# A change to a kernel

A Trainium2 kernel in raw Bass. Each change is traced through the code before it is run; then its result is given, and at the end why.

## The inputs

From the reference program:

~~~python
kernel_name = 'mk_adj_resnorm_d4_adj_r2_406b77'
~~~

The reference program's inputs, by name, type and shape:

~~~text
x: float32 [128, 128, 256]
adj: float32 [128, 128, 128]
nodemask: bool [128, 128]
L0_gnn_W_qkv: float32 [256, 1536]
L0_gnn_W_out: float32 [512, 256]
L0_gnn_b_out: float32 [256]
L1_gnn_W: float32 [256, 512]
L2_gnn_Wv: float32 [256, 256]
L2_gnn_bv: float32 [256]
L2_gnn_aw: float32 [512, 1]
L2_gnn_ab: float32 [1]
L2_gnn_Wk: float32 [3, 256, 256]
L2_gnn_bk: float32 [3, 256]
L3_gnn_W: float32 [256, 256]
L3_gnn_a: float32 [512, 1]
~~~

## The kernel

This version passes the check below. Parts that the changes do not touch are left out, as marked.

~~~python
from contextlib import ExitStack
import concourse.bass as bass
from concourse import mybir
F32 = mybir.dt.float32
BF16 = mybir.dt.bfloat16
F16 = mybir.dt.float16
U8 = mybir.dt.uint8
ALU = mybir.AluOpType
ACT = mybir.ActivationFunctionType
AX = mybir.AxisListType
B = 128
N = 128
D = 256
KT = D // 128
# ... lines 15 to 26 left out
def wait(eng, sem, count):
    if not isinstance(count, int) or count > 0:
        eng.wait_ge(sem, count)
class Chain:
# ... lines 31 to 39 left out
    def settle(self, count):
        self.eng.wait_ge(self.sem, count)
    def link(self, ins):
        self.settle(self.mark(ins))
# ... lines 44 to 52 left out
def program(nc, x, adj, adj_t, nodemask, w_qkv, w_out, b_out, w1_t, wv, bv, aw, ab, wk, bk, w3, a3, out):
    with ExitStack() as top:
        x_res = top.enter_context(nc.sbuf_tensor("x_res", [N, B, D], F32))
        ident = top.enter_context(nc.sbuf_tensor("ident", [128, 128], F32))
# ... lines 57 to 63 left out
def tools(nc, tag):
    ctx = ExitStack()
    def sb(name, shape, dt=F32):
        return ctx.enter_context(nc.sbuf_tensor(f"{tag}_{name}", shape, dt))
    def bank(name):
        return ctx.enter_context(nc.psum_tensor(f"{tag}_ps_{name}", [128, BANK], F32))
    return ctx, sb, bank
def layer0(nc, x_res, ident, consts, x, adj, nodemask, w_qkv, w_out, b_out):
# ... lines 72 to 74 left out
    ctx, sb, bank = tools(nc, "a")
    with ctx:
        w_raw = x_res[:, B - KT * 3 * INNER // D:B, :].rearrange("p g d -> p (g d)").rearrange("p (k c) -> p k c", k=KT)
# ... lines 78 to 93 left out
        xT_hi = sb("xT_hi", [128, KT, 2 * N], F16)
        xT_lo = sb("xT_lo", [128, KT, 2 * N], F16)
# ... lines 96 to 117 left out
        ps_score = [bank(f"score{i}") for i in range(2)]
        ps_probT, ps_ctx = bank("probT"), bank("ctx")
        ps_out = [bank(f"out{i}") for i in range(2)]
        ps_proj = [bank(f"proj{i}") for i in range(2)]
        sem = lambda name: ctx.enter_context(nc.semaphore(f"a_{name}"))
# ... lines 123 to 138 left out
        def there(t, r):
            return not isinstance(t, int) or 2 * t + r < GROUPS
        def copied(eng, m, chunk):
            who, k = COPY[chunk]
            wait(eng, projA if who == "A" else projD, PER[who] * m + k)
        block = nc.Block()
        with block:
            @block.sync
            def _(sp):
                cols = w_qkv.rearrange("(k p) (h i d) -> p k i h d", p=128, i=3, d=DH)
                for k in range(KT):
# ... lines 150 to 154 left out
                def load(t):
                    for p in range(2):
                        m = 2 * t + p
                        wait(sp, xb_done, m - 1)
                        wait(sp, proj_done, 7 * (m - 2) + 1)
                        sp.dma_start(x_in[p][:], x[bass.ds(2 * m, 2)].rearrange("g n d -> n g d")).then_inc(x_loaded[p], 16)
                        wait(sp, gate_done, m - 1)
# ... lines 162 to 165 left out
            def _(pool):
# ... lines 167 to 173 left out
                def add_bias(t, r):
# ... lines 175 to 178 left out
                    wait(pool, res_done, 2 * m - 2)
                    nc.gpsimd.tensor_tensor(xb[p][:], x_in[p][:], b_bc[:].unsqueeze(1).to_broadcast([N, 2, D]), ALU.add).then_inc(xb_done, 1)
                def prepare(t, r):
# ... lines 182 to 184 left out
                    wait(pool, attn, 4 * (m - 1))
                    steps_of_gate = [(e_adj[:], adj_in[p][:], ALU.add), (gate[p][:], mrow[:], ALU.mult)]
                    if isinstance(m, int) and m == 0:
                        pool.wait_ge(tables, 1)
                    for table, op in ((row_lambda, ALU.mult), (row_uniform, ALU.add)):
                        steps_of_gate.append((gate[p][:], table[:, bass.ds(2 * m, 2)].unsqueeze(2).to_broadcast([N, 2, N]), op))
                    for i, (in0, in1, op) in enumerate(steps_of_gate):
                        last = nc.gpsimd.tensor_tensor(gate[p][:], in0, in1, op)
# ... lines 193 to 195 left out
                def rstd_of(g, p):
                    wait(pool, var_done, g + 1)
                    nc.gpsimd.tensor_tensor(rstd[p][:], veps[p][:], minus_half[:], ALU.pow).then_inc(rstd_done, 1)
                def spread(t, r):
                    pool.wait_ge(x_most_done, 2 * t + r + 1)
                    nc.gpsimd.tensor_tensor(x_least[:], x_most[:], headroom[:], ALU.mult)
# ... lines 202 to 224 left out
            def _(act):
                def copy_chunk(t, r, chunk):
# ... lines 227 to 229 left out
                    if chunk == X:
                        act.wait_ge(scale_done, m + 1)
                        nc.scalar.mul(xT_hi[:].rearrange("p k n -> p (k n)"), src[:], x_inv[:]).then_inc(projA, 1)
                        return
                    if chunk == KB:
                        pairs = src[:].rearrange("p (c g n) -> p c g n", c=2, g=2)
                        nc.scalar.mul(kT[p][0:64, 2:4, :, 0, :], pairs[0:64], back[p][0:64, :])
                        nc.scalar.mul(kT[p][64:128, 2:4, :, 1, :], pairs[64:128], back[p][64:128, :]).then_inc(projA, 1)
# ... lines 238 to 243 left out
                    nc.scalar.mul(dst, src[:], back[p][:]).then_inc(projA, 1)
                def exp_adj(t, r):
                    m, p, k = group(t, r)
                    act.wait_ge(adj_loaded[p], 32 * (k + 1))
                    wait(act, gate_done, m)
                    nc.scalar.copy(mrow[:], mrow_in[p][:])
                    nc.scalar.activation(e_adj[:], adj_in[p][:], ACT.Exp, scale=-1.0).then_inc(e_done, 1)
                def exp_scores(u, p):
                    act.wait_ge(max_done, u + 1)
                    for h in range(UH):
                        last = nc.scalar.activation(prob[p][:, h, :], ps_score[p][:, h * N:(h + 1) * N], ACT.Exp,
                                                    bias=negmax[p][:, h:h + 1], scale=SCALE, accum_out=rowsum[p][:, h:h + 1])
# ... lines 256 to 281 left out
            def _(dve):
# ... lines 283 to 285 left out
                setup.link(nc.vector.tensor_scalar(neg_bf[:], mask_f[:], -1.0, BIG, ALU.add, ALU.mult))
# ... lines 287 to 291 left out
                nc.vector.tensor_scalar(row_lambda[:], ps_out[0][:, 0:B], LAMBDA, None, ALU.mult)
                nc.vector.tensor_scalar(row_uniform[:], ps_out[0][:, 0:B], -LAMBDA / N, LAMBDA / N, ALU.mult, ALU.add).then_inc(tables, 1)
# ... lines 294 to 302 left out
                def scale_of(t, r):
# ... lines 304 to 307 left out
                    nc.vector.tensor_scalar(back[p][:], x_scale[:], w.scale[:], None, ALU.mult).then_inc(scale_done, 1)
                def copy_x_lo(t, r):
# ... lines 310 to 312 left out
                    nc.vector.scalar_tensor_tensor(out=xT_lo[:].rearrange(flat), in0=ps_proj[(r + X) % 2][:], scalar=x_inv[:],
                                                   in1=xT_hi[:].rearrange(flat), op0=ALU.mult, op1=ALU.subtract).then_inc(projD, 1)
                def copy_ka(t, r):
# ... lines 316 to 318 left out
                    nc.vector.tensor_scalar(kT[p][0:64, 0:2, :, 0, :], src[0:64], back[p][0:64, :], None, ALU.mult)
                    nc.vector.tensor_scalar(kT[p][64:128, 0:2, :, 1, :], src[64:128], back[p][64:128, :], None, ALU.mult).then_inc(projD, 1)
# ... lines 321 to 323 left out
                def negated(u, p, found):
                    chain.settle(found)
                    nc.vector.tensor_scalar(negmax[p][:], top4[:], -SCALE, None, ALU.mult).then_inc(max_done, 1)
                def inverse(u, p):
                    dve.wait_ge(exp_done, u + 1)
                    return chain.mark(nc.vector.reciprocal(rinv[:], rowsum[p][:]))
                def factor(g, found):
                    chain.settle(found)
                    return chain.mark(nc.vector.tensor_scalar(rinv[:], rinv[:], row_lambda[:, bass.ds(g, 1)], None, ALU.mult))
                def weigh(p, gp, gg, found):
                    chain.settle(found)
                    for h in range(UH):
                        last = nc.vector.scalar_tensor_tensor(out=prob[p][:, h, :], in0=prob[p][:, h, :], scalar=rinv[:, h:h + 1],
                                                              in1=gate[gp][:, gg, :], op0=ALU.mult, op1=ALU.add)
                    last.then_inc(attn, 1)
                def residual(g, p, gg):
                    dve.wait_ge(out_done, g + 1)
                    nc.vector.tensor_tensor(y[gg][:], ps_out[gg][:, 0:D], xb[p][:, gg, :], ALU.add).then_inc(res_done, 1)
# ... lines 342 to 345 left out
                    nc.vector.tensor_scalar(veps[gg][:], mv[gg][:, 1:2], LN_EPS, None, ALU.add).then_inc(var_done, 1)
                def norm(g, gg):
                    dve.wait_ge(rstd_done, g + 1)
                    nc.vector.tensor_scalar(x_res[:, bass.ds(g, 1), :].rearrange("p a d -> p (a d)"), y[gg][:], mv[gg][:, 0:1], rstd[gg][:],
                                            ALU.subtract, ALU.mult).then_inc(ln_done, 1)
# ... lines 351 to 357 left out
                found = factor(0, inverse(0, 0))
# ... lines 359 to 365 left out
                def body(t):
                    chain.begin(t)
                    chain.at = chain.at + prologue
                    for r in range(2):
                        n = 2 * t + r
                        for u in range(4):
# ... lines 372 to 375 left out
                            if more:
                                found = inverse(unit + 1, (u + 1) % 2)
# ... lines 378 to 417 left out
            def _(pe):
# ... lines 419 to 421 left out
                def chunk(t, r, c):
                    m, p, k = group(t, r)
                    dst = ps_proj[(r + c) % 2]
                    if c < 2:
                        who, kth = COPY[c + 5]
                        wait(pe, projA if who == "A" else projD, PER[who] * (m - 1) + kth)
                    else:
                        copied(pe, m, c - 2)
                    if c == X:
                        pe.wait_ge(x_loaded[p], 16 * (k + 1))
                        for kt in range(KT):
                            for g in range(2):
                                last = nc.tensor.transpose(dst[:, (2 * kt + g) * N:(2 * kt + g + 1) * N],
                                                           x_in[p][:, g, kt * 128:(kt + 1) * 128], ident[:])
                    elif c in (V0, V1):
                        last = split_product(nc, dst[:], [[v[:, kt, (c - V0) * N:(c - V0 + 1) * N] for kt in range(KT)] for v in (xT_hi, xT_lo)],
                                             [[v[:, kt, 2 * INNER:3 * INNER] for kt in range(KT)] for v in (w.hi, w.lo)])
                    else:
# ... lines 440 to 442 left out
                        for i in range(2):
                            columns = slice(first + i * 128, first + (i + 1) * 128)
                            last = split_product(nc, dst[:, i * 2 * N:(i + 1) * 2 * N],
                                                 [[v[:, kt, columns] for kt in range(KT)] for v in (w.hi, w.lo)],
                                                 [[v[:, kt, :] for kt in range(KT)] for v in (xT_hi, xT_lo)])
                    last.then_inc(proj_done, 1)
                def score(t, r, u):
# ... lines 450 to 454 left out
                    wait(pe, exp_done, 4 * m + u - 1)
# ... lines 456 to 463 left out
                def turn(unit, u):
                    pe.wait_ge(attn, unit + 1)
                    wait(pe, turned_sb, unit)
# ... lines 467 to 476 left out
                def body(t):
                    for r in range(2):
                        n = 2 * t + r
                        for u in range(4):
# ... lines 481 to 491 left out
                            wait(pe, ctx_lo, unit)
                            wait(pe, ctx_hi, unit)
# ... lines 494 to 506 left out
                            if u % 2 == 0:
                                wait(pe, res_done, 2 * n + gg - 1)
# ... lines 509 to 515 left out
class Norm:
    def __init__(self, nc, sb, sem, consts):
# ... lines 518 to 524 left out
        self.shift = [sb(f"shift{p}", [N, 1]) for p in range(4)]
        self.y_done, self.var_done, self.rstd_done, self.ln_done = map(sem, "y_done var_done rstd_done ln_done".split())
    MARKS = 2
    def halves(self, dve, chain, g, r):
        dve.wait_ge(self.y_done, g + 1)
        return chain.mark(self.nc.vector.bn_stats(self.stats[r][:], self.y[r][:]))
    def whole(self, chain, r):
        return chain.mark(self.nc.vector.bn_aggr(self.mv[r][:], self.stats[r][:]))
    def variance(self, chain, r, found):
        chain.settle(found)
        self.nc.vector.tensor_scalar(self.veps[r][:], self.mv[r][:, 1:2], LN_EPS, None, ALU.add).then_inc(self.var_done, 1)
    def root(self, pool, g, r):
# ... lines 537 to 539 left out
        self.nc.gpsimd.tensor_tensor(self.shift[r][:], self.mv[r][:, 0:1], self.rstd[r][:], ALU.mult)
        pool.drain()
        self.nc.gpsimd.tensor_tensor(self.shift[r][:], self.shift[r][:], self.minus_one[:], ALU.mult).then_inc(self.rstd_done, 1)
    def result(self, act, dst, g, r):
        act.wait_ge(self.rstd_done, g + 1)
        self.nc.scalar.activation(dst, self.y[r][:], ACT.Identity, bias=self.shift[r][:], scale=self.rstd[r][:]).then_inc(self.ln_done, 1)
class Split:
    def __init__(self, sb, tag, columns, groups, raw=None):
        self.raw = sb(f"{tag}_raw", [128, KT, columns]) if raw is None else raw
        self.hi = sb(f"{tag}_hi", [128, KT, columns], F16)
        self.lo = sb(f"{tag}_lo", [128, KT, columns], F16)
# ... lines 551 to 553 left out
        self.scale = sb(f"{tag}_scale", [128, n])
        self.inverse = sb(f"{tag}_inverse", [128, n])
# ... lines 556 to 559 left out
    def spread(self, nc):
        return nc.gpsimd.partition_all_reduce(self.scale[:], self.most[:], 128, bass.bass_isa.ReduceOp.max)
    def divide(self, nc, link):
        link(nc.vector.tensor_scalar(self.scale[:], self.scale[:], HEADROOM, TINY, ALU.mult, ALU.max))
        link(nc.vector.reciprocal(self.inverse[:], self.scale[:]))
        for i, (a, b) in enumerate(self.groups):
            link(nc.vector.tensor_scalar(self.hi[:, :, a:b], self.raw[:, :, a:b], self.inverse[:, i:i + 1], None, ALU.mult))
            link(nc.vector.scalar_tensor_tensor(out=self.lo[:, :, a:b], in0=self.raw[:, :, a:b], scalar=self.inverse[:, i:i + 1],
                                                in1=self.hi[:, :, a:b], op0=ALU.mult, op1=ALU.subtract))
def split_product(nc, dst, left, right):
    passes = [(kt, a, b) for kt in range(KT) for a, b in ((0, 0), (0, 1), (1, 0))]
    for i, (kt, a, b) in enumerate(passes):
        last = nc.tensor.matmul(dst, left[a][kt], right[b][kt], start=i == 0, stop=i == len(passes) - 1)
    return last
def graph_of(x_res, g):
    return x_res[:, bass.ds(g, 1), :].rearrange("p a d -> p (a d)")
class Feed:
    def __init__(self, nc, sb, sem, bank, ident, x_res, adj_t):
# ... lines 578 to 580 left out
        self.hi = [sb(f"xT_hi{p}", [128, KT, 2 * N], F16) for p in range(2)]
        self.lo = [sb(f"xT_lo{p}", [128, KT, 2 * N], F16) for p in range(2)]
        self.ps = bank("x")
        self.turned, self.hi_done, self.lo_done = map(sem, "x_turned x_hi x_lo".split())
        self.x_loaded = [sem(f"x_loaded{p}") for p in range(2)]
        self.adj_loaded = [sem(f"adj_loaded{p}") for p in range(2)]
    def load(self, sp, adj_used, per_group, after=None):
        def body(t):
            for p in range(2):
                m = 2 * t + p
                wait(sp, self.turned, m - 1)
                sp.dma_start(self.x_in[p][:], self.x_res[:, bass.ds(2 * m, 2), :]).then_inc(self.x_loaded[p], 16)
                wait(sp, adj_used, per_group * (m - 1))
# ... lines 594 to 597 left out
    def transpose(self, pe, t, q):
        m, p, k = 2 * t + q, q % 2, t + q // 2
        pe.wait_ge(self.x_loaded[p], 16 * (k + 1))
        wait(pe, self.lo_done, m)
        for kt in range(KT):
            for g in range(2):
                last = self.nc.tensor.transpose(self.ps[:, (2 * kt + g) * N:(2 * kt + g + 1) * N],
                                                self.x_in[p][:, g, kt * 128:(kt + 1) * 128], self.ident[:])
        last.then_inc(self.turned, 1)
    def copy_hi(self, act, t, q):
        act.wait_ge(self.turned, 2 * t + q + 1)
        self.nc.scalar.copy(self.hi[q % 2][:].rearrange("p k n -> p (k n)"), self.ps[:]).then_inc(self.hi_done, 1)
    def copy_lo(self, dve, t, q):
        dve.wait_ge(self.hi_done, 2 * t + q + 1)
        flat = "p k n -> p (k n)"
        self.nc.vector.tensor_tensor(self.lo[q % 2][:].rearrange(flat), self.ps[:], self.hi[q % 2][:].rearrange(flat),
                                     ALU.subtract).then_inc(self.lo_done, 1)
    def graph(self, q, p):
        return [[w[q][:, kt, p * N:(p + 1) * N] for kt in range(KT)] for w in (self.hi, self.lo)]
def there(g):
    return not isinstance(g, int) or 0 <= g < B
def layer1(nc, x_res, ident, consts, adj_t, w1_t):
    DEG_EPS = 1e-6
    ctx, sb, bank = tools(nc, "b")
    with ctx:
        sem = lambda name: ctx.enter_context(nc.semaphore(f"b_{name}"))
# ... lines 624 to 628 left out
        ps_proj = [bank(f"proj{i}") for i in range(2)]
        ps_agg = [bank(f"agg{i}") for i in range(2)]
        w_loaded, w_most, w_spread, set_up, w_ready, proj_done, proj_sb, agg_done, z_done, dve_chain = map(
            sem, "w_loaded w_most w_spread set_up w_ready proj_done proj_sb agg_done z_done dve_chain".split())
        feed = Feed(nc, sb, sem, bank, ident, x_res, adj_t)
        ln = Norm(nc, sb, sem, consts)
        with nc.Block() as block:
            @block.sync
            def _(sp):
                halves = w1_t.rearrange("(h k p) o -> p k h o", h=2, p=128)
                for h in range(2):
                    sp.dma_start(w.raw[:, :, (1 - h) * D:(2 - h) * D], halves[:, :, h, :]).then_inc(w_loaded, 16)
                feed.load(sp, agg_done, 2)
            @block.gpsimd
            def _(pool):
                pool.wait_ge(w_most, 1)
                w.spread(nc).then_inc(w_spread, 1)
                def body(t):
                    for r in range(4):
                        g = 4 * t + r
                        if there(g - 1):
                            ln.root(pool, g - 1, (r - 1) % 4)
                steps(pool, B // 4, body)
                ln.root(pool, B - 1, 3)
            @block.scalar
            def _(act):
                feed.copy_hi(act, 0, 0)
                def body(t):
                    for r in range(4):
# ... lines 658 to 661 left out
                        wait(act, z_done, g - 1)
                        nc.scalar.mul(xw[r % 2][:, :, 0:D], ps_proj[r % 2][:].rearrange("p (h d) -> p h d", h=2), w.scale[:]).then_inc(proj_sb, 1)
                        if r % 2 == 0 and there(g + 2):
                            feed.copy_hi(act, t, r // 2 + 1)
                        if there(g - 3):
                            ln.result(act, graph_of(x_res, g - 3), g - 3, (r - 3) % 4)
                steps(act, B // 4, body)
                for r in range(1, 4):
                    ln.result(act, x_res[:, B - 4 + r, :], B - 4 + r, r)
                act.wait_ge(ln.ln_done, B)
            @block.vector
            def _(dve):
                dve.wait_ge(w_loaded, 32)
                w.magnitudes(nc).then_inc(w_most, 1)
                setup = Chain(dve, set_up)
                for p in range(2):
                    setup.link(nc.vector.memset(xw[p][:, :, D:D + 1], 1.0))
                dve.wait_ge(w_spread, 1)
                w.divide(nc, setup.link)
                nc.vector.memset(deg[:], 0.0).then_inc(w_ready, 1)
                feed.copy_lo(dve, 0, 0)
                feed.copy_lo(dve, 0, 1)
                chain = Chain(dve, dve_chain, per=4 * (2 + ln.MARKS), missing=ln.MARKS)
                def body(t):
                    chain.begin(t)
# ... lines 687 to 692 stand in the diff
                            halves = ln.halves(dve, chain, g - 1, last)
                        chain.settle(floor)
                        inverse = chain.mark(nc.vector.reciprocal(rdeg[:], deg[:]))
                        if stats:
                            chain.settle(halves)
                        chain.settle(inverse)
                        nc.vector.scalar_tensor_tensor(out=z[:], in0=ps_agg[p][:, 0:D], scalar=rdeg[:], in1=xw[p][:, 1, 0:D],
                                                       op0=ALU.mult, op1=ALU.add).then_inc(z_done, 1)
                        if stats:
                            whole = ln.whole(chain, last)
                        wait(dve, ln.ln_done, g - 3)
                        dve.wait_ge(z_done, g + 1)
                        nc.vector.scalar_tensor_tensor(out=ln.y[r][:], in0=z[:], scalar=0.0, in1=graph_of(x_res, g),
# ... lines 706 to 713 stand in the diff
                chain.begin(B // 4)
                chain.settle(ln.halves(dve, chain, B - 1, 3))
                nc.vector.memset(deg[:], 0.0)
                ln.variance(chain, 3, ln.whole(chain, 3))
            @block.tensor
            def _(pe):
                def aggregate(t, r):
                    g, p, q = 4 * t + r, r % 2, r // 2 % 2
                    pe.wait_ge(proj_sb, g + 1)
                    wait(pe, z_done, g - 1)
                    if p == 0:
                        pe.wait_ge(feed.adj_loaded[q], 16 * (t + 1))
                    nc.tensor.matmul(ps_agg[p][:, 0:D + 1], feed.adj_in[q][:, p, :], xw[p][:, 0, :], start=True, stop=True).then_inc(agg_done, 1)
                feed.transpose(pe, 0, 0)
                pe.wait_ge(w_ready, 1)
                def body(t):
                    for r in range(4):
                        g, p, q = 4 * t + r, r % 2, r // 2
                        if p == 0:
                            pe.wait_ge(feed.lo_done, 2 * t + q + 1)
                        wait(pe, proj_sb, g - 1)
                        split_product(nc, ps_proj[p][:], feed.graph(q, p), [[v[:, kt, :] for kt in range(KT)] for v in (w.hi, w.lo)]).then_inc(proj_done, 1)
                        if p == 0 and there(g + 2):
                            feed.transpose(pe, t, q + 1)
# ... lines 738 to 741 left out
def layer2(nc, x_res, ident, consts, adj_t, wv, bv, aw, ab, wk, bk):
# ... lines 743 to 745 left out
    ctx, sb, bank = tools(nc, "c")
    with ctx:
        sem = lambda name: ctx.enter_context(nc.semaphore(f"c_{name}"))
        S0 = K * D
        wa = Split(sb, "wa", D + 2, [(0, D), (D, D + 2)])
        wb = Split(sb, "wb", 2 * D, [(0, 2 * D)])
        wv_sb = sb("wv", [128, KT, D])
# ... lines 753 to 757 left out
        shift = sb("shift", [128, 2])
# ... lines 759 to 761 left out
        s_col = [sb(f"s_col{p}", [N, 2]) for p in range(2)]
        logit = sb("logit", [N, N])
# ... lines 764 to 770 left out
        ps_s, ps_ay, ps_az = bank("s"), bank("ay"), bank("az")
        ps_a = [bank(f"a{i}") for i in range(2)]
        ps_b = [bank(f"b{i}") for i in range(2)]
        w_loaded, w_most, w_spread, set_up, w_ready, dve_chain = map(sem, "w_loaded w_most w_spread set_up w_ready dve_chain".split())
        a_done, b_done, y2_sb, y01_sb, y0_biased, s_done, s_turned, logit_done, leaky_done, e_done, alpha_done = map(
            sem, "a_done b_done y2_sb y01_sb y0_biased s_done s_turned logit_done leaky_done e_done alpha_done".split())
        ay_done, z_done, az_done, h_done = map(sem, "ay_done z_done az_done h_done".split())
        feed = Feed(nc, sb, sem, bank, ident, x_res, adj_t)
        ln = Norm(nc, sb, sem, consts)
        WEIGHTS = 8 * 16
        with nc.Block() as block:
            @block.sync
            def _(sp):
                wk_v = wk.rearrange("c (k p) o -> c p k o", p=128)
                sp.dma_start(wa.raw[:, :, 0:D], wk_v[2]).then_inc(w_loaded, 16)
# ... lines 786 to 792 left out
                feed.load(sp, alpha_done, 2)
            @block.gpsimd
            def _(pool):
                pool.wait_ge(w_most, 1)
                wa.spread(nc)
                wb.spread(nc).then_inc(w_spread, 1)
                pool.wait_ge(w_ready, 1)
                def body(t):
                    for r in range(4):
                        g = 4 * t + r
                        pool.wait_ge(y01_sb, g + 1)
                        nc.gpsimd.tensor_tensor(y01[r][:, 0, :], y01[r][:, 0, :], b_sum[:], ALU.add).then_inc(y0_biased, 1)
                        if there(g - 4):
                            ln.root(pool, g - 4, r)
                steps(pool, B // 4, body)
                for r in range(4):
                    ln.root(pool, B - 4 + r, r)
            @block.scalar
            def _(act):
                feed.copy_hi(act, 0, 0)
                act.wait_ge(w_ready, 1)
                def body(t):
                    for r in range(4):
                        g = 4 * t + r
                        act.wait_ge(s_done, g + 1)
                        wait(act, ay_done, g - 1)
                        nc.scalar.mul(y2[r % 2][:, 0:D], ps_a[r % 2][:, 0:D], wa.scale[:, 0:1]).then_inc(y2_sb, 1)
                        act.wait_ge(b_done, g + 1)
                        wait(act, h_done, g - 3)
                        nc.scalar.mul(y01[r][:].rearrange("p c d -> p (c d)"), ps_b[r % 2][:], wb.scale[:]).then_inc(y01_sb, 1)
                        if r % 2 == 0 and there(g + 2):
                            feed.copy_hi(act, t, r // 2 + 1)
                        if there(g - 5):
                            ln.result(act, graph_of(x_res, g - 5), g - 5, (r - 5) % 4)
                        act.wait_ge(leaky_done, g + 1)
                        wait(act, alpha_done, g - 1)
                        nc.scalar.activation(e_leaky[r % 2][:], leaky[:], ACT.Exp).then_inc(e_done, 1)
                steps(act, B // 4, body, lead=2)
                for g in range(B - 5, B):
                    ln.result(act, x_res[:, g, :], g, g % 4)
                act.wait_ge(ln.ln_done, B)
            @block.vector
            def _(dve):
                dve.wait_ge(w_loaded, WEIGHTS)
                setup = Chain(dve, set_up)
                for c in range(2):
                    for k in range(KT):
                        setup.link(nc.vector.tensor_tensor(prod[:], wv_sb[:, k, :], aw_bc[:, c, :], ALU.mult))
                        setup.link(nc.vector.reduce_sum(wa.raw[:, k, D + c:D + c + 1], prod[:], AX.X))
                wa.magnitudes(nc)
                wb.magnitudes(nc).then_inc(w_most, 1)
                setup.link(nc.vector.tensor_tensor(prod[:], aw_bc[:, 0, :], aw_bc[:, 1, :], ALU.add))
                setup.link(nc.vector.tensor_tensor(prod[:], prod[:], bv_bc[:], ALU.mult))
                setup.link(nc.vector.reduce_sum(shift[:, 0:1], prod[:], AX.X))
                setup.link(nc.vector.tensor_tensor(shift[:, 0:1], shift[:, 0:1], ab_bc[:], ALU.add))
                setup.link(nc.vector.memset(shift[:, 1:2], 0.0))
                setup.link(nc.vector.tensor_tensor(b_sum[:], bk_bc[:, 0, :], bk_bc[:, 1, :], ALU.add))
                setup.link(nc.vector.tensor_tensor(b_sum[:], b_sum[:], bk_bc[:, 2, :], ALU.add))
                for p in range(2):
                    setup.link(nc.vector.memset(y2[p][:, D:D + 1], 1.0))
                dve.wait_ge(w_spread, 1)
                wa.divide(nc, setup.link)
                wb.divide(nc, setup.link)
                nc.vector.memset(row[:], 0.0).then_inc(w_ready, 1)
                feed.copy_lo(dve, 0, 0)
                chain = Chain(dve, dve_chain, per=4 * (2 + ln.MARKS), missing=2 * 2 + 4 * ln.MARKS)
                def body(t):
                    chain.begin(t)
                    for r in range(4):
                        slot(t, r)
                    if not (isinstance(t, int) and t > 0):
                        chain.end(t)
# ... lines 865 to 874 stand in the diff
                            dve.wait_ge(feed.adj_loaded[r1 // 2], 16 * ((t if r else t - 1) + 1))
                        nc.vector.tensor_tensor(alpha[r1][:], e_leaky[1 - p][:], feed.adj_in[r1 // 2][:, 1 - p, :], ALU.mult).then_inc(alpha_done, 1)
                    if there(g - 2):
                        dve.wait_ge(ay_done, g - 1)
                        floor = chain.mark(nc.vector.tensor_scalar(row[:], ps_ay[:, D:D + 1], SUM_EPS, None, ALU.add))
                    if there(g - 3):
                        dve.wait_ge(az_done, g - 2)
                        dve.wait_ge(y0_biased, g - 2)
                        nc.vector.scalar_tensor_tensor(out=h[:], in0=ps_az[:, 0:D], scalar=rrow[r3][:], in1=y01[r3][:, 0, :],
                                                       op0=ALU.mult, op1=ALU.add).then_inc(h_done, 1)
# ... lines 885 to 890 stand in the diff
                        chain.settle(inverse)
                        nc.vector.scalar_tensor_tensor(out=z[p][:], in0=ps_ay[:, 0:D], scalar=rrow[r2][:], in1=y01[r2][:, 1, :],
                                                       op0=ALU.mult, op1=ALU.add).then_inc(z_done, 1)
                    if new:
                        dve.wait_ge(s_turned, g + 1)
                        nc.vector.tensor_scalar(logit[:], ps_s[:, 0:N], s_col[p][:, 0:1], None, ALU.add).then_inc(logit_done, 1)
                    if there(g - 3):
                        if there(g - 4):
                            chain.settle(halves)
                        wait(dve, ln.ln_done, g - 6)
                        dve.wait_ge(h_done, g - 2)
                        nc.vector.scalar_tensor_tensor(out=ln.y[r3][:], in0=h[:], scalar=0.0, in1=graph_of(x_res, g - 3),
                                                       op0=ALU.max, op1=ALU.add).then_inc(ln.y_done, 1)
                    elif there(g - 4):
                        chain.settle(halves)
                        nc.vector.memset(row[:], 0.0)
                    if there(g - 4):
                        whole = ln.whole(chain, r4)
                    if new:
                        dve.wait_ge(logit_done, g + 1)
                        nc.vector.scalar_tensor_tensor(out=leaky[:], in0=logit[:], scalar=SLOPE, in1=logit[:],
                                                       op0=ALU.mult, op1=ALU.max).then_inc(leaky_done, 1)
                    if there(g - 4):
                        ln.variance(chain, r4, whole)
                    if new and p == 0 and there(g + 2):
                        feed.copy_lo(dve, t, r // 2 + 1)
                steps(dve, B // 4, body, lead=2)
                chain.begin(B // 4)
                for r in range(4):
                    slot(B // 4, r, new=False)
            @block.tensor
            def _(pe):
                feed.transpose(pe, 0, 0)
                pe.wait_ge(w_ready, 1)
                def product1(g, r):
                    pe.wait_ge(alpha_done, g + 1)
                    pe.wait_ge(y2_sb, g + 1)
                    wait(pe, z_done, g)
                    nc.tensor.matmul(ps_ay[:, 0:D + 1], alpha[r][:], y2[r % 2][:], start=True, stop=True).then_inc(ay_done, 1)
                def product2(g, r):
                    pe.wait_ge(z_done, g + 1)
                    wait(pe, h_done, g)
                    nc.tensor.matmul(ps_az[:, 0:D], alpha[r][:], z[r % 2][:], start=True, stop=True).then_inc(az_done, 1)
                def body(t):
                    for r in range(4):
                        g, p, q = 4 * t + r, r % 2, r // 2
                        if p == 0:
                            pe.wait_ge(feed.lo_done, 2 * t + q + 1)
                        wait(pe, y2_sb, g - 1)
                        split_product(nc, ps_a[p][:, 0:D + 2], feed.graph(q, p), [[v[:, kt, :] for kt in range(KT)] for v in (wa.hi, wa.lo)]).then_inc(a_done, 1)
                        wait(pe, y01_sb, g - 1)
                        split_product(nc, ps_b[p][:], feed.graph(q, p), [[v[:, kt, :] for kt in range(KT)] for v in (wb.hi, wb.lo)]).then_inc(b_done, 1)
                        if p == 0 and there(g + 2):
                            feed.transpose(pe, t, q + 1)
                        pe.wait_ge(s_done, g + 1)
                        wait(pe, logit_done, g)
                        nc.tensor.transpose(ps_s[:, 0:N], s_col[p][:, 1:2].to_broadcast([N, N]), ident[:]).then_inc(s_turned, 1)
# ... lines 948 to 955 left out
def layer3(nc, x_res, ident, consts, adj_t, w3, a3, out):
    SLOPE = 0.2
    NEG = -9000000000000000.0
    ctx, sb, bank = tools(nc, "d")
    with ctx:
        sem = lambda name: ctx.enter_context(nc.semaphore(f"d_{name}"))
# ... lines 962 to 964 left out
        s_col = [sb(f"s_col{p}", [N, 2]) for p in range(2)]
        penalty = [sb(f"penalty{p}", [N, 2, N]) for p in range(2)]
        logit = sb("logit", [N, N])
        leaky = [sb(f"leaky{p}", [N, N]) for p in range(2)]
        top1 = sb("top1", [N, 1])
        negmax = [sb(f"negmax{p}", [N, 1]) for p in range(2)]
        e_att = [sb(f"e_att{p}", [N, N]) for p in range(2)]
        e_sum = [sb(f"e_sum{p}", [N, 1]) for p in range(2)]
        r_sum = sb("r_sum", [N, 1])
        weight = [sb(f"weight{p}", [N, 1]) for p in range(2)]
        wh = [sb(f"wh{p}", [N, D]) for p in range(2)]
        minus1 = sb("minus1", [N, D])
        xm1 = [sb(f"xm1{p}", [N, D]) for p in range(4)]
        below = [sb(f"below{p}", [N, D]) for p in range(2)]
        e_h = [sb(f"e_h{p}", [N, D]) for p in range(2)]
# ... lines 980 to 986 stand in the diff
        w_done, s_done, s_turned, logit_done, max_done, e_done, weight_done, wh_sb, h_done, below_done, eh_done, pos_done, xm1_done, pen_done = map(
            sem, "w_done s_done s_turned logit_done max_done e_done weight_done wh_sb h_done below_done eh_done pos_done xm1_done pen_done".split())
        stored = [sem(f"stored{p}") for p in range(4)]
        feed = Feed(nc, sb, sem, bank, ident, x_res, adj_t)
        ln = Norm(nc, sb, sem, consts)
        with nc.Block() as block:
            @block.sync
            def _(sp):
                sp.dma_start(w.raw[:, :, 0:D], w3.rearrange("(k p) o -> p k o", p=128)).then_inc(w_loaded, 16)
                sp.dma_start(a_bc[:], a3.rearrange("(c o) a -> a c o", c=2).to_broadcast([128, 2, D])).then_inc(w_loaded, 16)
                feed.load(sp, pen_done, 1)
            @block.gpsimd
            def _(pool):
                nc.gpsimd.memset(minus1[:], -1.0).then_inc(minus_set, 1)
# ... lines 1001 to 1003 left out
                def store(g, r):
                    pool.wait_ge(eh_done, g + 1)
                    wait(pool, ln.ln_done, g - 3)
                    pool.wait_ge(pos_done, g + 1)
                    nc.gpsimd.tensor_tensor(ln.y[r][:], e_h[r % 2][:], pos[r % 2][:], ALU.add).then_inc(ln.y_done, 1)
                def slot(t, r, new=True):
                    g = 4 * t + r
                    if new:
                        wait(pool, pos_done, g - 3)
                        pool.wait_ge(minus_set, 1)
                        nc.gpsimd.tensor_tensor(xm1[r][:], graph_of(x_res, g), minus1[:], ALU.add).then_inc(xm1_done, 1)
                    if there(g - 2):
                        store(g - 2, (r - 2) % 4)
                    if there(g - 3):
                        ln.root(pool, g - 3, (r - 3) % 4)
                def body(t):
                    for r in range(4):
                        slot(t, r)
                steps(pool, B // 4, body, lead=2)
                for r in range(3):
                    slot(B // 4, r, new=False)
            @block.scalar
            def _(act):
                for r in range(4):
                    act.sem_inc(stored[r], 16)
# ... lines 1029 to 1040 stand in the diff
                        act.wait_ge(ln.ln_done, g - 4)
                        act.dma_start(out[bass.ds(g - 5, 1)].rearrange("a n d -> (a n) d"), o_sb[(r - 5) % 4][:]).then_inc(stored[(r - 5) % 4], 16)
                    if there(g - 4):
                        act.wait_ge(stored[r], 16 * t)
                        ln.result(act, o_sb[r][:], g - 4, r)
                    if there(g - 2):
                        act.wait_ge(below_done, g - 1)
                        wait(act, ln.y_done, g - 3)
                        nc.scalar.activation(e_h[p][:], below[p][:], ACT.Exp, scale=-1.0).then_inc(eh_done, 1)
                    if new:
                        act.wait_ge(max_done, g + 1)
                        wait(act, h_done, g - 1)
                        nc.scalar.activation(e_att[p][:], leaky[p][:], ACT.Exp, bias=negmax[p][:], accum_out=e_sum[p][:]).then_inc(e_done, 1)
                def body(t):
# ... lines 1055 to 1057 left out
                for r in range(5):
                    slot(B // 4 + r // 4, r % 4, new=False)
# ... lines 1060 to 1062 left out
            def _(dve):
                dve.wait_ge(w_loaded, 32)
                setup = Chain(dve, set_up)
                for c in range(2):
                    for k in range(KT):
                        setup.link(nc.vector.tensor_tensor(prod[:], w.raw[:, k, 0:D], a_bc[:, c, :], ALU.mult))
                        setup.link(nc.vector.reduce_sum(w.raw[:, k, D + c:D + c + 1], prod[:], AX.X))
                w.magnitudes(nc).then_inc(w_most, 1)
                dve.wait_ge(w_spread, 1)
                w.divide(nc, setup.link)
                nc.vector.memset(top1[:], 0.0).then_inc(w_ready, 1)
                feed.copy_lo(dve, 0, 0)
                chain = Chain(dve, dve_chain, per=4 * (3 + ln.MARKS), missing=1 + 3 * ln.MARKS)
                def slot(t, r, new=True):
                    g, p, q = 4 * t + r, r % 2, r // 2
# ... lines 1078 to 1099 stand in the diff
                        wait(dve, ln.y_done, g - 3)
                        dve.wait_ge(xm1_done, g - 1)
                        dve.wait_ge(below_done, g - 1)
                        nc.vector.scalar_tensor_tensor(out=pos[p][:], in0=ps_h[p][:, 0:D], scalar=0.0, in1=xm1[(r - 2) % 4][:],
                                                       op0=ALU.max, op1=ALU.add).then_inc(pos_done, 1)
# ... lines 1105 to 1111 stand in the diff
                    if there(g - 3):
                        whole = ln.whole(chain, (r - 3) % 4)
                    if new:
                        chain.settle(slope)
                        most = chain.mark(nc.vector.reduce_max(top1[:], leaky[p][:], AX.X))
                    if there(g - 3):
                        ln.variance(chain, (r - 3) % 4, whole)
                    if new:
                        chain.settle(most)
                        nc.vector.tensor_scalar(negmax[p][:], top1[:], -1.0, None, ALU.mult).then_inc(max_done, 1)
                        if p == 0 and there(g + 2):
                            feed.copy_lo(dve, t, q + 1)
                def body(t):
                    chain.begin(t)
                    for r in range(4):
                        slot(t, r)
                    if not (isinstance(t, int) and t > 0):
                        chain.end(t)
                steps(dve, B // 4, body)
                chain.begin(B // 4)
                for r in range(3):
                    slot(B // 4, r, new=False)
            @block.tensor
            def _(pe):
                feed.transpose(pe, 0, 0)
                pe.wait_ge(w_ready, 1)
                def product(g, p):
# ... lines 1139 to 1156 stand in the diff
                product(B - 1, 1)
def kernel(**inputs):
    import concourse.bacc as _bacc
    import numpy as _np
    from concourse import mybir as _mybir
    from concourse.bass_utils import run_bass_kernel_spmd as _run
    a = {k: _np.asarray(v) for k, v in inputs.items()}
    laid = {
        "x": a["x"],
        "adj": a["adj"],
        "adj_t": a["adj"].transpose(2, 0, 1),
        "nodemask": a["nodemask"],
        "w_qkv": a["L0_gnn_W_qkv"],
        "w_out": a["L0_gnn_W_out"],
# ... lines 1171 to 1191 left out
~~~

## The check

Each version is built for the chip and then run in the instruction-level simulator with its race detector on. The run must end, and the outputs must be finite and agree with the reference within bounds. A version can fail by a data race, a semaphore race, a deadlock, NaN or inf, wrong values, a read of memory that it has not written, or a refusal by the build. The simulator fills memory that was never written with NaN and refuses most reads of bytes that still belong to an earlier tile.

## Change 1, to the kernel above

~~~diff
--- before.py
+++ after.py
@@ -687,6 +687,8 @@
                     for r in range(4):
                         g, p, last = 4 * t + r, r % 2, (r - 1) % 4
                         stats = there(g - 1)
+                        if p == 1 and there(g + 3):
+                            feed.copy_lo(dve, t, r // 2 + 2)
                         dve.wait_ge(agg_done, g + 1)
                         floor = chain.mark(nc.vector.tensor_scalar(deg[:], ps_agg[p][:, D:D + 1], DEG_EPS, None, ALU.max))
                         if stats:
@@ -706,8 +708,6 @@
                                                        op0=ALU.max, op1=ALU.add).then_inc(ln.y_done, 1)
                         if stats:
                             ln.variance(chain, last, whole)
-                        if p == 1 and there(g + 3):
-                            feed.copy_lo(dve, t, r // 2 + 2)
                     if not (isinstance(t, int) and t > 0):
                         chain.end(t)
                 steps(dve, B // 4, body)
@@ -865,10 +865,6 @@
                 def slot(t, r, new=True):
                     g, p = 4 * t + r, r % 2
                     r1, r2, r3, r4 = (r - 1) % 4, (r - 2) % 4, (r - 3) % 4, r
-                    if new:
-                        dve.wait_ge(a_done, g + 1)
-                        nc.vector.scalar_tensor_tensor(out=s_col[p][:], in0=ps_a[p][:, D:D + 2], scalar=wa.scale[:, 1:2], in1=shift[:],
-                                                       op0=ALU.mult, op1=ALU.add).then_inc(s_done, 1)
                     if there(g - 1):
                         dve.wait_ge(e_done, g)
                         if r1 % 2 == 0:
@@ -885,6 +881,10 @@
                     if there(g - 2):
                         chain.settle(floor)
                         inverse = chain.mark(nc.vector.reciprocal(rrow[r2][:], row[:]))
+                    if new:
+                        dve.wait_ge(a_done, g + 1)
+                        nc.vector.scalar_tensor_tensor(out=s_col[p][:], in0=ps_a[p][:, D:D + 2], scalar=wa.scale[:, 1:2], in1=shift[:],
+                                                       op0=ALU.mult, op1=ALU.add).then_inc(s_done, 1)
                     if there(g - 4):
                         halves = ln.halves(dve, chain, g - 4, r4)
                     if there(g - 2):
@@ -980,7 +980,7 @@
         pos = [sb(f"pos{p}", [N, D]) for p in range(2)]
         o_sb = [sb(f"o_sb{p}", [N, D]) for p in range(4)]
         ps_s = bank("s")
-        ps_w = [bank(f"w{i}") for i in range(2)]
+        ps_w = [bank(f"w{i}") for i in range(4)]
         ps_h = [bank(f"h{i}") for i in range(2)]
         w_loaded, w_most, w_spread, set_up, w_ready, minus_set, dve_chain = map(
             sem, "w_loaded w_most w_spread set_up w_ready minus_set dve_chain".split())
@@ -1029,12 +1029,12 @@
                 feed.copy_hi(act, 0, 0)
                 def slot(t, r, new=True):
                     g, p = 4 * t + r, r % 2
-                    if there(g - 1):
-                        act.wait_ge(weight_done, g)
-                        nc.scalar.mul(wh[1 - p][:], ps_w[1 - p][:, 0:D], weight[1 - p][:]).then_inc(wh_sb, 1)
                     if there(g - 2):
                         act.wait_ge(h_done, g - 1)
                         nc.scalar.activation(below[p][:], ps_h[p][:, 0:D], ACT.Relu, scale=-1.0).then_inc(below_done, 1)
+                    if there(g - 1):
+                        act.wait_ge(weight_done, g)
+                        nc.scalar.mul(wh[1 - p][:], ps_w[(r - 1) % 4][:, 0:D], weight[1 - p][:]).then_inc(wh_sb, 1)
                     if new and p == 0 and there(g + 2):
                         feed.copy_hi(act, t, r // 2 + 1)
                     if there(g - 5):
@@ -1078,22 +1078,14 @@
                     if new and p == 0:
                         dve.wait_ge(feed.adj_loaded[q], 16 * (t + 1))
                         nc.vector.tensor_scalar(penalty[q][:], feed.adj_in[q][:], 0.5, NEG, ALU.is_le, ALU.mult).then_inc(pen_done, 1)
+                    if new:
+                        dve.wait_ge(w_done, g + 1)
+                        nc.vector.tensor_scalar(s_col[p][:], ps_w[r][:, D:D + 2], w.scale[:, 1:2], None, ALU.mult).then_inc(s_done, 1)
+                    if there(g - 3):
+                        halves = ln.halves(dve, chain, g - 3, (r - 3) % 4)
                     if there(g - 1):
                         dve.wait_ge(e_done, g)
                         inverse = chain.mark(nc.vector.reciprocal(r_sum[:], e_sum[1 - p][:]))
-                    if new:
-                        dve.wait_ge(w_done, g + 1)
-                        nc.vector.tensor_scalar(s_col[p][:], ps_w[p][:, D:D + 2], w.scale[:, 1:2], None, ALU.mult).then_inc(s_done, 1)
-                    if there(g - 1):
-                        chain.settle(inverse)
-                        nc.vector.tensor_scalar(weight[1 - p][:], r_sum[:], w.scale[:, 0:1], None, ALU.mult).then_inc(weight_done, 1)
-                    if there(g - 3):
-                        halves = ln.halves(dve, chain, g - 3, (r - 3) % 4)
-                    if new:
-                        dve.wait_ge(pen_done, 2 * t + q + 1)
-                        dve.wait_ge(s_turned, g + 1)
-                        nc.vector.scalar_tensor_tensor(out=logit[:], in0=ps_s[:, 0:N], scalar=s_col[p][:, 1:2], in1=penalty[q][:, p, :],
-                                                       op0=ALU.add, op1=ALU.add).then_inc(logit_done, 1)
                     if there(g - 2):
                         if there(g - 3):
                             chain.settle(halves)
@@ -1105,7 +1097,14 @@
                     elif there(g - 3):
                         chain.settle(halves)
                         nc.vector.memset(top1[:], 0.0)
+                    if there(g - 1):
+                        chain.settle(inverse)
+                        nc.vector.tensor_scalar(weight[1 - p][:], r_sum[:], w.scale[:, 0:1], None, ALU.mult).then_inc(weight_done, 1)
                     if new:
+                        dve.wait_ge(pen_done, 2 * t + q + 1)
+                        dve.wait_ge(s_turned, g + 1)
+                        nc.vector.scalar_tensor_tensor(out=logit[:], in0=ps_s[:, 0:N], scalar=s_col[p][:, 1:2], in1=penalty[q][:, p, :],
+                                                       op0=ALU.add, op1=ALU.add).then_inc(logit_done, 1)
                         dve.wait_ge(logit_done, g + 1)
                         slope = chain.mark(nc.vector.scalar_tensor_tensor(out=leaky[p][:], in0=logit[:], scalar=SLOPE, in1=logit[:],
                                                                           op0=ALU.mult, op1=ALU.max))
@@ -1139,18 +1138,24 @@
                     pe.wait_ge(wh_sb, g + 1)
                     wait(pe, pos_done, g - 1)
                     nc.tensor.matmul(ps_h[p][:, 0:D], e_att[p][:], wh[p][:], start=True, stop=True).then_inc(h_done, 1)
+                def project(t, r):
+                    g, q = 4 * t + r, r // 2
+                    if r % 2 == 0:
+                        pe.wait_ge(feed.lo_done, 2 * t + q + 1)
+                    wait(pe, wh_sb, g - 3)
+                    split_product(nc, ps_w[r % 4][:, 0:D + 2], feed.graph(q % 2, r % 2),
+                                  [[v[:, kt, :] for kt in range(KT)] for v in (w.hi, w.lo)]).then_inc(w_done, 1)
+                project(0, 0)
                 def body(t):
                     for r in range(4):
                         g, p, q = 4 * t + r, r % 2, r // 2
-                        if p == 0:
-                            pe.wait_ge(feed.lo_done, 2 * t + q + 1)
-                        wait(pe, wh_sb, g - 1)
-                        split_product(nc, ps_w[p][:, 0:D + 2], feed.graph(q, p), [[v[:, kt, :] for kt in range(KT)] for v in (w.hi, w.lo)]).then_inc(w_done, 1)
-                        if p == 0 and there(g + 2):
-                            feed.transpose(pe, t, q + 1)
                         pe.wait_ge(s_done, g + 1)
                         wait(pe, logit_done, g)
                         nc.tensor.transpose(ps_s[:, 0:N], s_col[p][:, 0:1].to_broadcast([N, N]), ident[:]).then_inc(s_turned, 1)
+                        if there(g + 1):
+                            project(t, r + 1)
+                        if p == 0 and there(g + 2):
+                            feed.transpose(pe, t, q + 1)
                         if there(g - 1):
                             product(g - 1, 1 - p)
                 steps(pe, B // 4, body)
~~~

### Trace

**Step 1. Inventory.**
- Layer 1, DVE body: `feed.copy_lo(dve, t, r // 2 + 2)` moves from the end of an odd slot to before `dve.wait_ge(agg_done, g + 1)`. It touches `lo[q % 2]`, `hi[q % 2]`, `feed.ps`, `hi_done` and `lo_done`.
- Layer 2, DVE slot: the `s_col[p]` block (`a_done`, `ps_a[p]`, `s_done`) moves from the top to after the `rrow` reciprocal.
- Layer 3, banks: `ps_w` grows from 2 to 4.
- Layer 3, ACT: `below` (g-2) now precedes `wh` (g-1), which reads `ps_w[(r - 1) % 4]`.
- Layer 3, DVE: the new order is penalty, s_col(g), halves(g-3), inverse(g-1), pos(g-2), weight(g-1), logit(g), leaky.
- Layer 3, PE: the new `project` runs one group ahead. `project(0, 0)` comes before the loop, and `feed.transpose` now follows the projection.

**Step 2. Layer 1: can the moved copy overwrite `lo` early?** At g=4t+1 the copy writes `lo[0]` for pair 2t+2, while PE reads `lo[0]` for groups 4t and 4t+1. The `agg_done` wait for this slot now comes later.
The copy still waits `hi_done >= 2t+3`. That increment comes from ACT slot 4t+2, which needs `turned >= 2t+3`. PE issues those transposes in its slot 4t+2, after `split_product` of 4t+2 and so after that of 4t+1. The Trainium skill, TensorE page, states that matmuls start and complete in program order, so `turned` implies the reads of `lo[0]` are over. `dve.wait_ge(self.hi_done, 2 * t + q + 1)` closes it. For r=3, pair 2t+3 is covered likewise by slot 4t+4.

**Step 3. Layer 1: does the earlier wait make a cycle?** DVE slot 5 waits `hi_done >= 5`, hence ACT slot 6. There `wait(act, z_done, g - 1)` asks for 5, meaning z of group 4, issued in DVE slot 4. ACT slot 5's result(2) needs variance(2), from DVE slot 3. PE projection 6 needs `lo_done >= 4`, given in DVE slot 3, and `proj_sb >= 5`. The transpose of pair 4 needs `lo_done >= 4`. SP's adj load before that x load needs `agg_done >= 4`, so only groups to 3.
Slot 7 waits `hi_done >= 6`. ACT slot 8 needs z of group 6, and projection 8 needs `lo_done >= 5` from DVE slot 5. At g=125 `there(128)` is false, and at g=123 pair 63 is copied. Whether the omitted aggregate call names g or g-1, nothing needed here depends on DVE's current z. No cycle appears.

**Step 4. Layer 2: s_col after the other work.** The same `s_col[p]` bytes were last read by group g-2's PE transpose and logit. DVE waited `s_turned >= g-1` in slot g-2, and its own wait for `logit_done >= g-1` there covers the logit. The new write is safe. The logit's scalar read of `s_col` follows `s_turned >= g+1`, which PE gives only after `s_done >= g+1`. In `ps_a[p]`, ACT reads after `s_done`, and PE rewrites after `y2_sb >= g-1`, so the three engines stay apart. Chain marks keep their order: floor, inverse, halves, whole.

**Step 5. Layer 2: deadlock?** DVE slot g now waits `e_done >= g`, `ay_done >= g-1` and `az_done >= g-2` before incrementing `s_done` to g+1. PE slot g waits `s_done >= g+1`. If PE ran product1(g-2) only after that wait in slot g, the two would block each other. The calls sit in omitted lines 948 to 955.
The printed facts are eight lines and helper arguments that allow product1(g-1), product2(g-2), one `steps` line and three tail calls, which makes exactly eight. Calls with g-2 and g-3 would need five tail calls, unless looped. Layer 3's printed product also uses g-1. Under the g-1/g-2 arrangement, product1(g-2) and product2(g-3) lie in PE slot g-1. They need alpha(g-2) and z(g-3), both from DVE slot g-1, so slot g is free. `e_done >= g` comes from ACT slot g-1. ACT slot g alone waits for the new s_done. This remains unseen but probable.

**Step 6. Layer 3 banks.** `ps_s` 1, `ps_w` 4, `ps_h` 2 and `feed.ps` 1 make 8, and `Norm` receives no `bank`. Layer 0 already uses 2+1+1+2+2 = 8, so no outer PSUM tensor exists. It fits exactly.

**Step 7. Layer 3 projection indices.** `project(t, r + 1)` at r=3 gives g=4t+4, q=2, `ps_w[0]`, `graph(0, 0)` and `lo_done >= 2t+3`. That is pair 2t+2, copied at the end of DVE slot 4t+2. At r=1 it asks `lo_done >= 2t+2`, from slot 4t. Bank reuse: project(4) waits `wh_sb >= 1`, which is wh(0), the last reader of bank 0. Does DVE's s_col(0) read also end first? wh(0) waits `weight_done >= 1`, later on DVE's queue than s_col(0) and after `s_turned >= 1`, so yes. At g=127 `there(128)` stops the projection. ACT drain slot 128 reads `ps_w[3]`, group 127: correct.

**Step 8. Layer 3 feed buffers.** In PE slot 4t the transpose of pair 2t+1 follows project(4t+1). The `hi[1]`/`lo[1]` overwritten afterwards held pair 2t-1, whose projections precede it on PE. `wait(pe, self.lo_done, m)` still protects `feed.ps`.

**Step 9. Layer 3 deadlock, slot g=6.** DVE s_col(6) needs project(6), in PE slot 5 before product(4). That needs `s_done >= 6`, `wh_sb >= 3` and `lo_done >= 4`, all from slots up to 5. halves(3) needs Pool's store(3) in its slot 5, with e_h(3) from ACT slot 5 and pos(3) from DVE slot 5. inverse(5) needs e_att(5) in ACT slot 5. pos(4) needs below(4) from ACT slot 6, which waits `h_done >= 5`: product(4), needing wh(4) from ACT slot 5.
Here the ACT swap matters. With `wh` first, ACT would wait weight(5), which DVE now issues after pos(4). With `below` first, the ring is open. wh(5) then waits weight(5), copy_hi waits PE slot 6's transpose, and that needs only s_col(6), `logit_done >= 6` and `wh_sb >= 4` for project(7). product(5) waits wh(5). No cycle is present.

**Step 10. Layer 3 hazards from moved blocks.** `wh[1 - p]` was read by product(g-3), and `h_done >= g-1` has just been waited. ACT reads `ps_h[p]` before DVE does, held by `below_done`, and PE rewrites after `pos_done >= g-1`. `weight[1 - p]` was last read by wh(g-3), before e_att(g-1) and `e_done >= g`. stats is settled before `whole` in both branches. Marks remain 5 per slot, and the first trip lacks one inverse and three halves/whole pairs: 1 + 6, matching `missing`. `slope` and `most` keep their settles.

**Step 11. Tail.** DVE slot 128 runs halves(125), inverse(127), pos(126), weight(127). ACT slot 128 gives below(126) then wh(127), so `product(B - 1, 1)` runs. Slot 129's below(127) and pos(127) follow, and slot 130 takes the `elif`.

**Step 12. Weighing.** No fault is established. The riskiest new access is the early projection into `ps_w[r % 4]`, closed by `wait(pe, wh_sb, g - 3)`. The early `lo` copy is closed by `hi_done`. The residual doubt is a layer 2 deadlock through the unprinted PE product calls. The forecast is a pass.

Verdict before the run: it passes the check (chance of passing: 88 in 100).

### Result

The version passed the check.

## Why change 1 passed

A near version deadlocked:

~~~text
DeadlockException: Deadlock detected!
simulate(): machine quiescent with 15 timeline(s) still parked — deadlock:
  Core 0: DVE waits for ACT, ACT waits for DVE.
  The program has branches, so an instruction said to be still to come may never run.
  Core 0: DVE is stuck at I-5488 (TensorScalarPtr, kernel.py:1095): d_below_done (Sem205) is 0 and must be >= 1. ACT I-5119 (Activation, kernel.py:1037) would add 1, but comes 1 instruction after I-5117, where ACT is stuck; 15 more instructions would add to it.
  Core 0: ACT is stuck at I-5117 (Activation, kernel.py:1034): d_weight_done (Sem202) is 1 and must be >= 2. DVE I-5490 (TensorScalarPtr, kernel.py:1102) would add 1, but comes 1 instru
~~~

From that version to this one:

~~~diff
--- before.py
+++ after.py
@@ -1030,10 +1030,10 @@
                 def slot(t, r, new=True):
                     g, p = 4 * t + r, r % 2
+                    if there(g - 2):
+                        act.wait_ge(h_done, g - 1)
+                        nc.scalar.activation(below[p][:], ps_h[p][:, 0:D], ACT.Relu, scale=-1.0).then_inc(below_done, 1)
                     if there(g - 1):
                         act.wait_ge(weight_done, g)
                         nc.scalar.mul(wh[1 - p][:], ps_w[(r - 1) % 4][:, 0:D], weight[1 - p][:]).then_inc(wh_sb, 1)
-                    if there(g - 2):
-                        act.wait_ge(h_done, g - 1)
-                        nc.scalar.activation(below[p][:], ps_h[p][:, 0:D], ACT.Relu, scale=-1.0).then_inc(below_done, 1)
                     if new and p == 0 and there(g + 2):
                         feed.copy_hi(act, t, r // 2 + 1)
~~~

The tightest place is layer 3. DVE now issues `weight(g-1)` after `pos(g-2)`, and `pos` carries `dve.wait_ge(below_done, g - 1)`. ACT must therefore be able to issue `below(g-2)` without that weight. It can, because the ACT slot now starts with `act.wait_ge(h_done, g - 1)` and the `ACT.Relu` activation, and `act.wait_ge(weight_done, g)` follows. `h_done >= g-1` needs product(g-2), whose `wh` comes from the previous ACT slot.

The near version keeps the wh block first. In slot g=2, ACT stops at `d_weight_done`, which "is 1 and must be >= 2". DVE stops at `d_below_done`, which "is 0 and must be >= 1", one group earlier in its data. Each missing increment lies later on the other engine's queue: `below(0)` behind ACT's wait, weight(1) behind DVE's `pos(0)`. The rule comes from the code and the message: instructions on one engine issue in program order, so two crossed waits never clear.

The early projection is safe separately: `wait(pe, wh_sb, g - 3)` holds `ps_w[r % 4]` until its last reader is done.

On a chip. No chip run of this version is shown, and a pass in the simulator leaves that open.

The trace in hindsight. The forecast was right. Step 9 decided it: it says that with `wh` first, ACT would wait for weight(5), "which DVE now issues after pos(4)". The near version's message shows that same ring at slot 2. The word "only" in step 9 is too strong: the transpose in PE slot 6 also waits for `x_loaded` and for `lo_done >= 4`. The latter comes from DVE slot 4, so the ring stays open. The recounts hold: 8 PSUM banks, 5 marks per slot with 7 missing on the first trip, `wh_sb >= 1` for project(4), and `lo_done >= 2t+3` at r=3. Step 5 rested on left-out lines, inferring product1(g-1) and product2(g-2) from a count of eight lines. The pass settles that layer 2 does not deadlock in the simulator, though it does not show those lines. Step 3 left open which group the omitted aggregate call names and argued that neither form makes a cycle; the pass agrees, though it does not show which form is used.

To carry over. When a change moves an increment on one engine behind another wait, find the engine that supplies this wait. Check, for the first slot in which both exist, that its supplying instruction stands before its own wait on the moved increment.
